# A change to a kernel

A Trainium2 kernel in raw Bass. Each change is traced through the code before it is run; then its result is given, and at the end why.

## The inputs

From the reference program:

~~~python
kernel_name = 'mk_vit_tower_d1_tok_img512_r4_b161ea'
~~~

The reference program's inputs, by name, type and shape:

~~~text
x: float32 [16, 3, 112, 112]
L0_tok_W_patch: float32 [768, 128]
L0_tok_b_patch: float32 [128]
L0_tok_pos_embed: float32 [1, 49, 128]
L0_tok_W_coord: float32 [128, 8]
L0_tok_b_coord: float32 [8]
L0_tok_W_spinor: float32 [128, 4]
L0_tok_b_spinor: float32 [4]
L0_tok_W_embed: float32 [8, 128]
L0_tok_b_embed: float32 [128]
L0_tok_ln_gamma: float32 [128]
L0_tok_ln_beta: float32 [128]
L0_tok_W_out: float32 [128, 128]
L0_tok_b_out: float32 [128]
L0_attn_Wq: float32 [128, 128]
L0_attn_bq: float32 [128]
L0_attn_Wk: float32 [128, 128]
L0_attn_bk: float32 [128]
L0_attn_Wv: float32 [128, 128]
L0_attn_bv: float32 [128]
L0_attn_gn_w: float32 [128]
L0_attn_gn_b: float32 [128]
L0_attn_gamma: float32 []
L0_ffn_Wr: float32 [128, 64]
L0_ffn_sWg: float32 [2, 128, 128]
L0_ffn_sWu: float32 [2, 128, 128]
L0_ffn_sWd: float32 [2, 128, 128]
L0_ffn_Wg: float32 [64, 128, 128]
L0_ffn_Wu: float32 [64, 128, 128]
L0_ffn_Wd: float32 [64, 128, 128]
~~~

## The kernel

This version passes the check below. Parts that the changes do not touch are left out, as marked.

~~~python
from contextlib import ExitStack
import numpy as np
import concourse.bass as bass
from concourse import mybir
ALU = mybir.AluOpType
ACT = mybir.ActivationFunctionType
AX = mybir.AxisListType
F32 = mybir.dt.float32
F32R = mybir.dt.float32r
BATCH, CHANNELS, IMG, PATCH = 16, 3, 112, 16
GRID = IMG // PATCH
SEQ = GRID * GRID
TOKENS = BATCH * SEQ
DIM = 128
PDIM = CHANNELS * PATCH * PATCH
KCHUNKS = PDIM // 128
COORD, SPINOR = 8, 4
# ... lines 18 to 23 stand in the diff
PAIR = 2 * SEQ
PAIRS = TOKENS // PAIR
HALF = TOKENS // 2
QUAD = PAIRS // 2
BITS = 6
SENT = 8
WCOLS = 3 * DIM
STEP = 3
# ... lines 32 to 45 stand in the diff
    keep = same & (diff >= 0)
    cpair = np.zeros((PAIR, PAIR + 2 * BITS * PAIR), np.float32)
    cpair[:, 0:PAIR] = same
    for b in range(BITS):
        bit = (np.maximum(diff, 0) >> b) & 1
        mask = keep if b == 0 else np.ones_like(keep)
        cpair[:, PAIR * (1 + b):PAIR * (2 + b)] = bit * mask
        cpair[:, PAIR * (1 + BITS + b):PAIR * (2 + BITS + b)] = (1 - bit) * mask
    return c128, cpair
def build(nc, patches, w_patch, pos, cols, bias_cs, rows, small_w, embed_w, gamma, c128_d, cpair_d,
          experts_w, out):
    with ExitStack() as ctx:
        def sb(name, shape, dt=F32):
            return ctx.enter_context(nc.sbuf_tensor(name, shape, dt))
        def sem(name):
# ... lines 61 to 67 stand in the diff
        rowv = sb("rowv", [PAIR, 4, DIM])
        smallw = sb("smallw", [128, CS + 4 * DIM + EXPERTS])
# ... lines 70 to 89 stand in the diff
        tB = sb("tB", [128, TOKENS])
# ... lines 91 to 111 stand in the diff
        prob = sb("prob", [PAIR, PAIRS, EXPERTS + SENT])
        gate = sb("gate", [PAIR, PAIRS, EXPERTS])
        repl = v_tok[:, :, :].rearrange("p c n -> p (c n)")[:, 0:PAIRS * (EXPERTS + SENT)].rearrange(
            "p (c n) -> p c n", c=PAIRS)
        top8 = sb("top8", [PAIR, PAIRS, 8])
        r_stat = sb("r_stat", [PAIR, 4, PAIRS])
        x_hi = sb("x_hi", [128, TOKENS], F32R)
        x_lo = sb("x_lo", [128, TOKENS], F32R)
        w_hi = sb("w_hi", [128, STEP, WCOLS], F32R)
        w_lo = sb("w_lo", [128, STEP, WCOLS], F32R)
        gate_bc = sb("gate_bc", [128, STEP, TOKENS])
        weighted = gate_bc[0:PAIR, :, :].rearrange("p a n -> p (a n)")[:, 0:PAIRS * DIM].rearrange("p (c n) -> p c n", c=PAIRS)
        hid_hi = sb("hid_hi", [128, RING, HALF], F32R)
        hid_lo = sb("hid_lo", [128, RING, HALF], F32R)
        ps = ctx.enter_context(nc.psum_tensor("ps", [128, 8, 512], F32))
        def wide(j, b, m=128):
            return ps[0:m, 4 * j + b, 0:HALF]
        def tall(c, b, n=DIM):
            return ps[0:PAIR, 4 * (c // QUAD) + b, (c % QUAD) * n:(c % QUAD + 1) * n]
        def talls(j, b, n=DIM):
            return ps[0:PAIR, 4 * j + b, 0:QUAD * n].rearrange("p (c n) -> p c n", n=n)
        def turned(c, bank, m=128):
            return ps[0:m, bank, (c % QUAD) * PAIR:(c % QUAD + 1) * PAIR]
        def qs(j):
            return slice(j * QUAD, (j + 1) * QUAD)
        def hs(j):
            return slice(j * HALF, (j + 1) * HALF)
# ... lines 139 to 145 stand in the diff
        gates_stored = sem("gates_stored")
        gate_in = [sem(f"gate_in{k}") for k in range(STEP)]
        out_stored = sem("out_stored")
        p_embed = sem("p_embed")
# ... lines 150 to 152 left out
        p_bias = sem("p_bias")
        p_h = sem("p_h")
        p_turn1 = sem("p_turn1")
        p_q = sem("p_q")
        p_k = sem("p_k")
        p_v = sem("p_v")
        p_score = sem("p_score")
        p_attn = sem("p_attn")
        p_gmean = sem("p_gmean")
        p_gvar = sem("p_gvar")
        p_turn2 = sem("p_turn2")
# ... lines 164 to 169 stand in the diff
        a_sq = sem("a_sq")
        a_turn1 = sem("a_turn1")
        a_q = sem("a_q")
        a_k = sem("a_k")
        a_gmean = sem("a_gmean")
        a_gsq = sem("a_gsq")
        a_xhi = sem("a_xhi")
        a_y2T = sem("a_y2T")
# ... lines 178 to 185 stand in the diff
        g_half = sem("g_half")
        v_prep = sem("v_prep")
        v_x = sem("v_x")
        v_cs = sem("v_cs")
# ... lines 190 to 200 stand in the diff
        v_gsum = sem("v_gsum")
        v_cen = sem("v_cen")
# ... lines 203 to 208 stand in the diff
        pool_chain = sem("pool_chain")
        gu_hi_ready = sem("gu_hi_ready")
# ... lines 211 to 215 left out
        silu_ready = sem("silu_ready")
        gated_ready = sem("gated_ready")
# ... lines 218 to 224 stand in the diff
        gu_cols, dn_cols = slice(0, 2 * DIM), slice(2 * DIM, WCOLS)
        def raw(e, cols):
# ... lines 227 to 232 left out
                return
            eng.wait_ge(s, value)
# ... lines 235 to 243 stand in the diff
                    sp.dma_start(smallw[:], small_w).then_inc(in_small, 16)
                    sp.dma_start(embw[:], embed_w).then_inc(in_small, 16)
            sp.dma_start(c128[:], c128_d).then_inc(in_const, 16)
            sp.dma_start(rowv[:], rows.broadcast_to([PAIR, 4, DIM])).then_inc(in_const, 16)
            sp.dma_start(gam[:, 0:1], gamma.broadcast_to([PAIR, 1])).then_inc(in_const, 16)
            sp.dma_start(cpair[:], cpair_d).then_inc(in_const, 16)
            n = ALL_EXPERTS // WLOADS
            for g in range(WLOADS):
                sp.dma_start(raw_w[:, g * n:(g + 1) * n, :], experts_w[:, g * n:(g + 1) * n, :]).then_inc(in_experts, 16)
            def load_gate(e, k):
                sp.dma_start(gate_bc[:, k, :], gates_dram[bass.ds(e, 1), :].broadcast_to([128, TOKENS])).then_inc(gate_in[k], 16)
            for j in range(2):
                sp.wait_ge(v_gateT, j + 1)
                sp.dma_start(gates_dram[SHARED:, hs(j)], gateT[:, hs(j)]).then_inc(gates_stored, 16)
            sp.wait_ge(gates_stored, 32)
            sp.wait_ge(v_h2, 2)
            for e in range(SHARED, STEP):
                load_gate(e, e)
            with sp.Fori(1, ROUNDS) as t:
                for k in range(STEP):
                    sp.wait_ge(gated_ready, UNITS * t - UNITS + 2 * k + 2)
                    load_gate(STEP * t + k, k)
            for j in range(2):
                sp.wait_ge(fin_ready, j + 1)
                sp.dma_start(out[:, hs(j)], tC[:, hs(j)]).then_inc(out_stored, 16)
            sp.wait_ge(out_stored, 32)
        @block.gpsimd
        def _(pool):
            steps = [0]
            def link(ins):
                steps[0] += 1
                ins.then_inc(pool_chain, 1)
                pool.wait_ge(pool_chain, steps[0])
# ... lines 277 to 310 stand in the diff
            def rounds(t, first):
                for u in range(UNITS):
# ... lines 313 to 320 left out
                    nc.gpsimd.tensor_tensor(gated[:, k, :], silu[:, k, :], gate_bc[:, u // 2, hs(u % 2)],
                                            ALU.mult).then_inc(gated_ready, 1)
# ... lines 323 to 325 left out
        @block.scalar
        def _(act):
# ... lines 328 to 366 stand in the diff
                nc.scalar.activation(g_mean[:, j * gh:(j + 1) * gh], ps[0:PAIR, 4 * j, 0:gh], ACT.Copy,
                                     scale=1.0 / (SEQ * HD)).then_inc(a_gmean, 1)
# ... lines 369 to 378 stand in the diff
                copy(x_hi[:, hs(j)], wide(j, 3), a_xhi)
            def router_exp(j):
                act.wait_ge(v_logit, j + 1)
                nc.scalar.activation(prob[:, qs(j), 0:EXPERTS], gate[:, qs(j), :], ACT.Exp).then_inc(a_exp, 1)
            def residual(j):
                act.wait_ge(p_resT, j + 1)
# ... lines 385 to 395 stand in the diff
            def gate_up_hi(e, k):
                at_least(act, up_ready, 2 * e - 2 * STEP + 2)
                nc.scalar.activation(w_hi[:, k, gu_cols], raw(e, gu_cols), ACT.Copy).then_inc(gu_hi_ready, 1)
            def down_hi(e, k):
                at_least(act, down_done, 2 * e - 2 * STEP + 2)
                nc.scalar.activation(w_hi[:, k, dn_cols], raw(e, dn_cols), ACT.Copy).then_inc(dn_hi_ready, 1)
            gate_up_hi(0, 0)
# ... lines 403 to 408 stand in the diff
                at_least(act, down_done, n - RING + 1)
                nc.scalar.activation(hid_hi[:, k, :], ps[:, 2 * k + 1, 0:HALF], ACT.Copy).then_inc(hid_hi_ready, 1)
            def rounds(t, first, final):
                for u in range(UNITS):
# ... lines 413 to 415 left out
                    nc.scalar.activation(silu[:, u % RING, :], ps[:, 2 * (u % RING), 0:HALF], ACT.Silu).then_inc(silu_ready, 1)
# ... lines 417 to 428 left out
        def _(dve):
            steps = [0]
            def link(ins):
                steps[0] += 1
                ins.then_inc(dve_chain, 1)
                dve.wait_ge(dve_chain, steps[0])
# ... lines 435 to 465 stand in the diff
                link(last)
# ... lines 467 to 495 stand in the diff
                dve.wait_ge(p_v, j + 1)
                nc.vector.tensor_tensor(v_tok[:, qs(j), :], talls(j, 2), bv.unsqueeze(1).broadcast_to([PAIR, QUAD, DIM]),
                                        ALU.add).then_inc(v_v, 1)
# ... lines 499 to 509 stand in the diff
            def by_head(ap):
                return ap.rearrange("p c (h d) -> p (c h) d", d=HD)
            def over_head(t, j):
                return t[:, j * gh:(j + 1) * gh].unsqueeze(2).broadcast_to([PAIR, gh, HD])
            def group_sum(j):
                dve.wait_ge(p_attn, QUAD * (j + 1))
                nc.vector.tensor_reduce(g_sum[:, j * gh:(j + 1) * gh], by_head(talls(j, 1)), AX.X,
                                        ALU.add).then_inc(v_gsum, 1)
            def group_center(j):
# ... lines 519 to 527 stand in the diff
                                        AX.X, ALU.add).then_inc(v_gsum, 1)
            def group_var(j):
                dve.wait_ge(p_gvar, j + 1)
# ... lines 531 to 543 stand in the diff
                nc.vector.tensor_tensor(h_tok[:, qs(j), :], h_tok[:, qs(j), :], weighted[:, qs(j), :],
# ... lines 545 to 553 stand in the diff
                                        ALU.subtract).then_inc(v_xlo, 1)
            over_experts = [PAIR, QUAD, EXPERTS]
            def over(i, j):
                return r_stat[:, i, qs(j)].unsqueeze(2).broadcast_to(over_experts)
            def router_max(j):
                dve.wait_ge(p_logit, j + 1)
                link(nc.vector.tensor_reduce(r_stat[:, 0, qs(j)], talls(j, 2, EXPERTS), AX.X, ALU.max))
                nc.vector.tensor_tensor(gate[:, qs(j), :], talls(j, 2, EXPERTS), over(0, j), ALU.subtract).then_inc(v_logit, 1)
            def router_top(j):
                probs = prob[:, qs(j), 0:EXPERTS]
                dve.wait_ge(a_exp, j + 1)
                link(nc.vector.tensor_reduce(r_stat[:, 1, qs(j)], probs, AX.X, ALU.add))
                link(nc.vector.reciprocal(r_stat[:, 2, qs(j)], r_stat[:, 1, qs(j)]))
                dve.wait_ge(g_prep, 1)
                link(nc.vector.tensor_tensor(probs, probs, over(2, j), ALU.mult))
                for c in range(j * QUAD, (j + 1) * QUAD):
                    last = nc.vector.max(top8[:, c, :], prob[:, c, :])
                link(last)
                link(nc.vector.memset(top8[:, qs(j), TOPK:], -1.0))
                for c in range(j * QUAD, (j + 1) * QUAD):
                    last = nc.vector.match_replace(repl[:, c, :], top8[:, c, :], prob[:, c, :], -2.0)
                link(last)
                link(nc.vector.tensor_reduce(r_stat[:, 0, qs(j)], top8[:, qs(j), 0:TOPK], AX.X, ALU.add))
                link(nc.vector.reciprocal(r_stat[:, 3, qs(j)], r_stat[:, 0, qs(j)]))
                link(nc.vector.scalar_tensor_tensor(out=gate[:, qs(j), :], in0=repl[:, qs(j), 0:EXPERTS], scalar=-1.5,
                                                    in1=probs, op0=ALU.is_lt, op1=ALU.mult))
                nc.vector.tensor_tensor(gate[:, qs(j), :], gate[:, qs(j), :], over(3, j), ALU.mult).then_inc(v_gate, 1)
# ... lines 581 to 591 stand in the diff
            group_center(0)
            decayed(QUAD + 2)
            group_squares(0)
# ... lines 595 to 611 stand in the diff
                at_least(dve, up_ready, 2 * e - 2 * STEP + 2)
                nc.vector.tensor_tensor(w_lo[:, k, gu_cols], raw(e, gu_cols), w_hi[:, k, gu_cols].bitcast(F32),
# ... lines 614 to 621 left out
            router_max(1)
            router_top(1)
# ... lines 624 to 629 left out
            def rounds(t, first, final):
                for u in range(UNITS):
# ... lines 632 to 635 left out
                    nc.vector.tensor_tensor(up, up, gated[:, k, :], ALU.mult).then_inc(hid_ready, 1)
# ... lines 637 to 648 left out
            for j in range(2):
                dve.wait_ge(down_done, UNITS * ROUNDS - 1 + j)
                nc.vector.tensor_tensor(tC[:, hs(j)], ps[:, 6 + j, 0:HALF], tA[:, hs(j)], ALU.add).then_inc(fin_ready, 1)
# ... lines 652 to 689 stand in the diff
                pe.wait_ge(a_turn1, j + 1)
                mm(wide(j, 0), w_q, tA[:, hs(j)], start=True, stop=True).then_inc(p_q, 1)
                mm(wide(j, 1), w_k, tA[:, hs(j)], start=True, stop=True).then_inc(p_k, 1)
                for c in range(j * QUAD, (j + 1) * QUAD):
# ... lines 694 to 700 stand in the diff
                    pe.wait_ge(a_k, j + 1)
                for g in range(2):
# ... lines 703 to 714 stand in the diff
                gh = HEADS * QUAD
                pe.wait_ge(v_gsum, n)
                mm(ps[0:PAIR, 4 * j + b, 0:gh], same_image, g_sum[:, j * gh:(j + 1) * gh], start=True, stop=True).then_inc(s, 1)
            def turn_normalised(j):
                pe.wait_ge(v_norm2, j + 1)
                turn(j, 4 * j + 3, n_tok, p_turn2)
            def logits(j):
                pe.wait_ge(a_y2T, j + 1)
                for c in range(j * QUAD, (j + 1) * QUAD):
                    ins = mm(tall(c, 2, EXPERTS), tB[:, pr(c)], w_router, start=True, stop=True)
                ins.then_inc(p_logit, 1)
            def residual(j):
                pe.wait_ge(g_sumres, j + 1)
                turn(j, 4 * j + 1, h_tok, p_resT)
# ... lines 729 to 738 stand in the diff
            scores(QUAD + 2)
            attend(QUAD + 1)
            group_total(2, 0, 2, p_gvar)
            scores(QUAD + 3)
            attend(QUAD + 2)
            attend(QUAD + 3)
# ... lines 745 to 757 left out
            def down(t, u, first, last):
# ... lines 759 to 765 left out
                split_product(ps[:, 6 + u % 2, 0:HALF], w_hi[:, e, 2 * DIM:], w_lo[:, e, 2 * DIM:], hid_hi[:, k, :],
                              hid_lo[:, k, :], first, last).then_inc(down_done, 1)
            def unit(t, u, between):
# ... lines 769 to 773 left out
                split_product(ps[:, 2 * k, 0:HALF], w_hi[:, e, 0:DIM], w_lo[:, e, 0:DIM], x_hi[:, hs(u % 2)],
                              x_lo[:, hs(u % 2)], True, True).then_inc(gate_ready, 1)
# ... lines 776 to 778 left out
                split_product(ps[:, 2 * k + 1, 0:HALF], w_hi[:, e, DIM:2 * DIM], w_lo[:, e, DIM:2 * DIM],
                              x_hi[:, hs(u % 2)], x_lo[:, hs(u % 2)], True, True).then_inc(up_ready, 1)
# ... lines 781 to 793 left out
                down(ROUNDS - 1, u, False, True)
# ... lines 795 to 801 stand in the diff
    a = {k.replace("L0_", ""): np.asarray(v) for k, v in inputs.items()}
    c128, cpair = layout_constants()
    x = a["x"].reshape(BATCH, CHANNELS, GRID, PATCH, GRID, PATCH).transpose(1, 3, 5, 0, 2, 4)
    embed = np.zeros((CS, 2 * DIM), np.float32)
    embed[0:COORD, 0:DIM] = a["tok_W_embed"]
    embed[COORD:, DIM:] = 1.0
# ... lines 808 to 814 stand in the diff
                          a["attn_bk"]], axis=1),
        "bias_cs": np.concatenate([a["tok_b_coord"], a["tok_b_spinor"]])[:, None],
        "rows": np.stack([a["tok_b_out"], a["attn_bv"], a["attn_gn_w"], a["attn_gn_b"]])[None],
        "small_w": np.concatenate([a["tok_W_coord"], a["tok_W_spinor"], a["tok_W_out"], a["attn_Wq"].T, a["attn_Wk"].T,
                                   a["attn_Wv"].T, a["ffn_Wr"]], axis=1),
        "embed_w": embed,
        "gamma": a["attn_gamma"].reshape(1, 1),
        "c128": c128,
        "cpair": cpair,
        "experts_w": np.concatenate(gates_up, axis=2).transpose(1, 0, 2),
# ... lines 825 to 835 left out
~~~

## The check

Each version is built for the chip and then run in the instruction-level simulator with its race detector on. The run must end, and the outputs must be finite and agree with the reference within bounds. A version can fail by a data race, a semaphore race, a deadlock, NaN or inf, wrong values, a read of memory that it has not written, or a refusal by the build. The simulator fills memory that was never written with NaN and refuses most reads of bytes that still belong to an earlier tile.

## Change 1, to the kernel above

~~~diff
--- before.py
+++ after.py
@@ -18,6 +18,8 @@
 CS = COORD + SPINOR
 HEADS = 8
 HD = DIM // HEADS
+TILE_ROWS = 64
+TILE_HEADS = TILE_ROWS // HD
 EXPERTS, SHARED, TOPK = 64, 2, 6
 ALL_EXPERTS = EXPERTS + SHARED
 EPS = 1e-5
@@ -32,14 +34,15 @@
 ROUNDS = ALL_EXPERTS // STEP
 UNITS = 2 * STEP
 RING = 3
+ATTN_BUFS = 3
 LAG = 3
 WLOADS = 6
 def layout_constants():
-    c128 = np.zeros((128, 128 + 128 + HEADS + 1), np.float32)
+    c128 = np.zeros((128, 128 + 128 + TILE_HEADS + 1), np.float32)
     c128[:, 0:128] = np.eye(128)
     c128[:, 128:256] = np.eye(128) - 1.0 / 128
-    c128[:, 256:256 + HEADS] = np.arange(128)[:, None] // HD == np.arange(HEADS)[None, :]
-    c128[:, 256 + HEADS] = 1.0 / 128
+    c128[:, 256:256 + TILE_HEADS] = np.arange(128)[:, None] // HD % TILE_HEADS == np.arange(TILE_HEADS)[None, :]
+    c128[:, 256 + TILE_HEADS] = 1.0 / 128
     tok = np.arange(PAIR)
     same = tok[:, None] // SEQ == tok[None, :] // SEQ
     diff = tok[None, :] - tok[:, None]
@@ -61,7 +64,7 @@
             return ctx.enter_context(nc.semaphore(name))
         gates_dram = nc.dram_tensor("gates_dram", [ALL_EXPERTS, TOKENS], F32, kind="Internal").ap()
         raw_w = sb("raw_w", [128, ALL_EXPERTS, WCOLS])
-        c128 = sb("c128", [128, 256 + HEADS + 1])
+        c128 = sb("c128", [128, 256 + TILE_HEADS + 1])
         cpair = sb("cpair", [PAIR, PAIR * (1 + 2 * BITS)])
         colv = sb("colv", [128, 6])
         csb = sb("csb", [CS, 1])
@@ -70,20 +73,23 @@
         embw = sb("embw", [CS, 2 * DIM])
         posT = sb("posT", [128, SEQ])
         gam = sb("gam", [PAIR, BITS])
+        warm = sb("warm", [1, 1])
         ident = c128[:, 0:128]
         center = c128[:, 128:256]
-        head_mask = c128[:, 256:256 + HEADS]
-        mean_col = c128[:, 256 + HEADS:257 + HEADS]
+        head_mask = c128[:, 256:256 + TILE_HEADS]
+        mean_col = c128[:, 256 + TILE_HEADS:257 + TILE_HEADS]
         same_image = cpair[:, 0:PAIR]
         b_patch, b_embed, ln_gamma, ln_beta, bq, bk = (colv[:, i:i + 1] for i in range(6))
         b_out, bv, gn_w, gn_b = (rowv[:, i, :] for i in range(4))
         w_cs = smallw[:, 0:CS]
         w_out, w_q, w_k, w_v = (smallw[:, CS + i * DIM:CS + (i + 1) * DIM] for i in range(4))
         w_router = smallw[:, CS + 4 * DIM:]
-        big = sb("big", [128, 8 * TOKENS])
-        pat = big[:, 0:KCHUNKS * TOKENS].rearrange("p (k t) -> p k t", k=KCHUNKS)
+        big = sb("big", [128, (TILE_HEADS + ATTN_BUFS) * TOKENS])
+        assert KCHUNKS * TOKENS + PDIM <= (TILE_HEADS + ATTN_BUFS) * TOKENS
+        pat = big[:, 0:KCHUNKS * TOKENS].rearrange("p (j k t) -> p j k t", j=2, k=KCHUNKS)
         wpat = big[:, KCHUNKS * TOKENS:KCHUNKS * TOKENS + PDIM].rearrange("p (k n) -> p k n", k=KCHUNKS)
-        q_blk = big[:, :].rearrange("p (h t) -> p h t", h=HEADS)
+        q_one = big[:, 0:TILE_HEADS * TOKENS].rearrange("p (h t) -> p h t", h=TILE_HEADS)
+        attn = big[0:PAIR, TILE_HEADS * TOKENS:].rearrange("p (r t) -> p r t", r=ATTN_BUFS)
         silu, gated = (big[:, i * RING * HALF:(i + 1) * RING * HALF].rearrange("p (r n) -> p r n", r=RING)
                        for i in range(2))
         tA = sb("tA", [128, TOKENS])
@@ -91,21 +97,21 @@
         tC = sb("tC", [128, TOKENS])
         w_og = sb("w_og", [128, DIM])
         beta_bc = sb("beta_bc", [128, PAIR])
-        bq_mask = sb("bq_mask", [128, HEADS])
+        bq_mask = sb("bq_mask", [128, TILE_HEADS])
         h_tok = sb("h_tok", [PAIR, PAIRS, DIM])
         n_tok = sb("n_tok", [PAIR, PAIRS, DIM])
         v_tok = sb("v_tok", [PAIR, PAIRS, DIM])
         out_bias = sb("out_bias", [PAIR, DIM])
         decay = sb("decay", [PAIR, PAIR])
         dfac = sb("dfac", [PAIR, PAIR])
-        attn = sb("attn", [PAIR, 2, HEADS * PAIR])
-        cs_val, cs_sq = attn[0:CS, 0, :], attn[0:CS, 1, :]
-        gateT = attn[0:EXPERTS, 0, :]
+        narrow = sb("narrow", [EXPERTS, 2, TOKENS])
+        cs_val, cs_sq = narrow[0:CS, 0, :], narrow[0:CS, 1, :]
+        gateT = narrow[:, 0, :]
         stat = sb("stat", [PAIR, PAIRS, 6])
         mv = sb("mv", [PAIR, PAIRS, 2])
         var_eps = sb("var_eps", [PAIR, 3, PAIRS])
         rstd = sb("rstd", [PAIR, 3, PAIRS])
-        half_neg = sb("half_neg", [PAIR, PAIRS])
+        half_neg = sb("half_neg", [PAIR, HEADS * QUAD])
         g_sum = sb("g_sum", [PAIR, HEADS * PAIRS])
         g_mean = sb("g_mean", [PAIR, HEADS * PAIRS])
         g_rstd = sb("g_rstd", [PAIR, HEADS * PAIRS])
@@ -139,7 +145,7 @@
         def pr(c):
             return slice(c * PAIR, (c + 1) * PAIR)
         in_w = sem("in_w")
-        in_patch = [sem(f"in_patch{k}") for k in range(KCHUNKS)]
+        in_patch = [[sem(f"in_patch{j}{p}") for p in range(KCHUNKS // 2)] for j in range(2)]
         in_small = sem("in_small")
         in_const = sem("in_const")
         in_experts = sem("in_experts")
@@ -164,6 +170,7 @@
         p_logit = sem("p_logit")
         p_resT = sem("p_resT")
         p_gateT = sem("p_gateT")
+        a_warm = sem("a_warm")
         a_cs = sem("a_cs")
         a_man = sem("a_man")
         a_bq = sem("a_bq")
@@ -178,8 +185,8 @@
         a_exp = sem("a_exp")
         a_resT = sem("a_resT")
         g_prep = sem("g_prep")
-        g_decay = sem("g_decay")
-        g_pow = sem("g_pow")
+        g_pow = [sem(f"g_pow{i}") for i in range(3)]
+        g_groot = sem("g_groot")
         g_res = sem("g_res")
         g_ones = sem("g_ones")
         g_sumres = sem("g_sumres")
@@ -190,11 +197,11 @@
         v_q = sem("v_q")
         v_h = sem("v_h")
         v_norm2 = sem("v_norm2")
-        v_wt = sem("v_wt")
+        g_wt = sem("g_wt")
         v_enh = sem("v_enh")
         v_xc = sem("v_xc")
         v_bias = sem("v_bias")
-        v_var = sem("v_var")
+        v_var = [sem(f"v_var{i}") for i in range(3)]
         v_norm = sem("v_norm")
         v_v = sem("v_v")
         v_mask = sem("v_mask")
@@ -203,6 +210,8 @@
         v_h2 = sem("v_h2")
         v_xlo = sem("v_xlo")
         v_logit = sem("v_logit")
+        g_gam = sem("g_gam")
+        v_decay = sem("v_decay")
         v_gate = sem("v_gate")
         v_gateT = sem("v_gateT")
         dve_chain = sem("dve_chain")
@@ -218,7 +227,6 @@
         hid_ready = sem("hid_ready")
         hid_hi_ready = sem("hid_hi_ready")
         hid_lo_ready = sem("hid_lo_ready")
-        a_gsd = sem("a_gsd")
         v_gvar = sem("v_gvar")
         down_done = sem("down_done")
         fin_ready = sem("fin_ready")
@@ -235,9 +243,10 @@
         @block.sync
         def _(sp):
             sp.dma_start(wpat, w_patch).then_inc(in_w, 16)
-            for k in range(KCHUNKS):
-                sp.dma_start(pat[:, k, :], patches[:, k, :]).then_inc(in_patch[k], 16)
-                if k == 0:
+            for j in range(2):
+                for p in range(KCHUNKS // 2):
+                    sp.dma_start(pat[:, j, 2 * p:2 * p + 2, :], patches[:, j, 2 * p:2 * p + 2, :]).then_inc(in_patch[j][p], 16)
+                if j == 0:
                     sp.dma_start(colv[:], cols).then_inc(in_small, 16)
                     sp.dma_start(posT[:], pos).then_inc(in_small, 16)
                     sp.dma_start(csb[:], bias_cs).then_inc(in_small, 16)
@@ -277,34 +286,46 @@
             nc.gpsimd.memset(half_neg[:], -0.5).then_inc(g_half, 1)
             nc.gpsimd.memset(prob[:, :, EXPERTS:], -1.0).then_inc(g_prep, 1)
             pool.wait_ge(in_const, 64)
-            for b in range(1, BITS):
+            for b in range(1, BITS - 1):
                 link(nc.gpsimd.tensor_tensor(gam[:, b:b + 1], gam[:, b - 1:b], gam[:, b - 1:b], ALU.mult))
-            for b in range(BITS):
-                bit = cpair[:, PAIR * (1 + b):PAIR * (2 + b)]
-                nbit = cpair[:, PAIR * (1 + BITS + b):PAIR * (2 + BITS + b)]
-                dst = decay[:] if b == 0 else dfac[:]
-                link(nc.gpsimd.tensor_scalar(dst, bit, gam[:, b:b + 1], None, ALU.mult))
-                link(nc.gpsimd.tensor_tensor(dst, dst, nbit, ALU.add))
-                if b:
-                    link(nc.gpsimd.tensor_tensor(decay[:], decay[:], dfac[:], ALU.mult))
+            b = BITS - 1
+            nc.gpsimd.tensor_tensor(gam[:, b:b + 1], gam[:, b - 1:b], gam[:, b - 1:b], ALU.mult).then_inc(g_gam, 1)
             pool.wait_ge(g_half, 1)
-            def inverse_root(n, stage, j):
-                pool.wait_ge(v_var, n)
+            def inverse_root(stage, j):
+                pool.wait_ge(v_var[stage], j + 1)
                 nc.gpsimd.tensor_tensor(rstd[:, stage, qs(j)], var_eps[:, stage, qs(j)], half_neg[:, 0:QUAD],
-                                        ALU.pow).then_inc(g_pow, 1)
-            inverse_root(1, 0, 0)
-            inverse_root(2, 0, 1)
-            inverse_root(3, 1, 0)
-            inverse_root(4, 1, 1)
-            for j in range(2):
+                                        ALU.pow).then_inc(g_pow[stage], 1)
+            gh = HEADS * QUAD
+            def shifted_residual(j):
                 pool.wait_ge(v_norm, j + 1)
                 nc.gpsimd.tensor_tensor(h_tok[:, qs(j), :], h_tok[:, qs(j), :],
                                         gn_b.unsqueeze(1).broadcast_to([PAIR, QUAD, DIM]), ALU.add).then_inc(g_res, 1)
-            for j in range(2):
-                inverse_root(5 + j, 2, j)
+            def group_gain(j):
+                pool.wait_ge(v_cen, j + 1)
+                nc.gpsimd.tensor_tensor(weighted[:, qs(j), :], n_tok[:, qs(j), :],
+                                        gn_w.unsqueeze(1).broadcast_to([PAIR, QUAD, DIM]), ALU.mult).then_inc(g_wt, 1)
+            def group_root(j):
+                pool.wait_ge(v_gvar, j + 1)
+                nc.gpsimd.tensor_tensor(g_rstd[:, j * gh:(j + 1) * gh], g_sum[:, j * gh:(j + 1) * gh], half_neg[:],
+                                        ALU.pow).then_inc(g_groot, 1)
+            def residual_sum(j):
                 pool.wait_ge(v_norm2, j + 1)
                 nc.gpsimd.tensor_tensor(h_tok[:, qs(j), :], h_tok[:, qs(j), :], n_tok[:, qs(j), :],
                                         ALU.add).then_inc(g_sumres, 1)
+            inverse_root(0, 0)
+            inverse_root(1, 0)
+            inverse_root(0, 1)
+            inverse_root(1, 1)
+            shifted_residual(0)
+            shifted_residual(1)
+            group_gain(0)
+            group_root(0)
+            inverse_root(2, 0)
+            group_gain(1)
+            residual_sum(0)
+            group_root(1)
+            inverse_root(2, 1)
+            residual_sum(1)
             pool.wait_ge(v_h2, 2)
             nc.gpsimd.memset(gate_bc[:, 0:SHARED, :], 1.0).then_inc(g_ones, 1)
             pool.wait_ge(g_ones, 1)
@@ -328,39 +349,42 @@
             def copy(out_ap, in_ap, s):
                 nc.scalar.activation(out_ap, in_ap, ACT.Copy).then_inc(s, 1)
             act.wait_ge(in_small, 80)
-            for j in range(2):
+            nc.scalar.activation(warm[:], csb[0:1, :], ACT.Exp).then_inc(a_warm, 1)
+            def spinor_square(j):
                 act.wait_ge(p_cs, j + 1)
                 nc.scalar.activation(cs_sq[:, hs(j)], wide(j, 1, CS), ACT.Square, bias=csb[:, 0:1]).then_inc(a_cs, 1)
-            for j in range(2):
+            def manifold(j):
                 act.wait_ge(p_man, 2 * j + 1)
                 nc.scalar.activation(tB[:, hs(j)], wide(j, 2), ACT.Identity, bias=b_embed).then_inc(a_man, 1)
-            for j in range(2):
+            def centred_square(j):
                 act.wait_ge(p_center, j + 1)
                 act.wait_ge(v_enh, j + 1)
                 nc.scalar.activation(tB[:, hs(j)], wide(j, 0), ACT.Square).then_inc(a_sq, 1)
+            def masked_query(j):
+                act.wait_ge(p_q, j + 1)
+                for h in range(TILE_HEADS // 2):
+                    ins = nc.scalar.activation(q_one[:, h, hs(j)], wide(j, 0), ACT.Identity, bias=bq_mask[:, h:h + 1],
+                                               scale=head_mask[:, h:h + 1])
+                ins.then_inc(a_q, 1)
+            def keys(j):
+                act.wait_ge(p_k, j + 1)
+                nc.scalar.activation(tB[:, hs(j)], wide(j, 1), ACT.Identity, bias=bk).then_inc(a_k, 1)
+            def turned_input(j):
+                act.wait_ge(p_turn1, j + 1)
+                copy(tA[:, hs(j)], wide(j, 3), a_turn1)
+            spinor_square(0)
+            manifold(0)
+            centred_square(0)
+            spinor_square(1)
+            manifold(1)
+            centred_square(1)
             act.wait_ge(in_const, 64)
             nc.scalar.activation(bq_mask[:], head_mask, ACT.Copy, scale=bq).then_inc(a_bq, 1)
             act.wait_ge(a_bq, 1)
-            def masked_query(j, h):
-                nc.scalar.activation(q_blk[:, h, hs(j)], wide(j, 0), ACT.Identity, bias=bq_mask[:, h:h + 1],
-                                     scale=head_mask[:, h:h + 1]).then_inc(a_q, 1)
-            def keys(j):
-                act.wait_ge(p_k, j + 1)
-                nc.scalar.activation(tB[:, hs(j)], wide(j, 1), ACT.Identity, bias=bk).then_inc(a_k, 1)
-            act.wait_ge(p_turn1, 1)
-            copy(tA[:, hs(0)], wide(0, 3), a_turn1)
-            act.wait_ge(p_q, 1)
-            masked_query(0, 0)
-            masked_query(0, 1)
-            keys(0)
-            act.wait_ge(p_turn1, 2)
-            copy(tA[:, hs(1)], wide(1, 3), a_turn1)
-            masked_query(0, 2)
-            masked_query(0, 3)
-            act.wait_ge(p_q, 2)
-            for h in range(HEADS // 2):
-                masked_query(1, h)
-            keys(1)
+            for j in range(2):
+                turned_input(j)
+                masked_query(j)
+                keys(j)
             gh = HEADS * QUAD
             def group_mean(j):
                 act.wait_ge(p_gmean, j + 1)
@@ -369,10 +393,6 @@
             def group_square(j):
                 act.wait_ge(v_cen, j + 1)
                 nc.scalar.activation(v_tok[:, qs(j), :], n_tok[:, qs(j), :], ACT.Square).then_inc(a_gsq, 1)
-            def group_root(j):
-                act.wait_ge(v_gvar, j + 1)
-                nc.scalar.activation(g_mean[:, j * gh:(j + 1) * gh], g_sum[:, j * gh:(j + 1) * gh],
-                                     ACT.Sqrt).then_inc(a_gsd, 1)
             def normalised(j):
                 act.wait_ge(p_turn2, j + 1)
                 copy(tB[:, hs(j)], wide(j, 3), a_y2T)
@@ -385,11 +405,9 @@
                 copy(tA[:, hs(j)], wide(j, 1), a_resT)
             group_mean(0)
             group_square(0)
-            group_root(0)
             normalised(0)
             group_mean(1)
             group_square(1)
-            group_root(1)
             residual(0)
             router_exp(0)
             act.wait_ge(in_experts, 16 * WLOADS)
@@ -403,6 +421,7 @@
             gate_up_hi(1, 1)
             normalised(1)
             router_exp(1)
+            nc.scalar.activation(warm[:], csb[0:1, :], ACT.Silu).then_inc(a_warm, 1)
             residual(1)
             def hidden_hi(n, k):
                 act.wait_ge(hid_ready, n + 1)
@@ -435,31 +454,39 @@
             dve.wait_ge(in_small, 80)
             nc.vector.tensor_scalar(w_og[:], w_out, ln_gamma, None, ALU.mult).then_inc(v_prep, 1)
             nc.vector.tensor_copy(beta_bc[:], ln_beta.broadcast_to([128, PAIR])).then_inc(v_prep, 1)
-            for j in range(2):
+            def embed(j):
                 dve.wait_ge(p_embed, j + 1)
                 nc.vector.scalar_tensor_tensor(
                     out=tA[:, hs(j)].rearrange("p (b s) -> p b s", s=SEQ),
                     in0=wide(j, 0).rearrange("p (b s) -> p b s", s=SEQ), scalar=b_patch,
                     in1=posT[:].unsqueeze(1).broadcast_to([128, BATCH // 2, SEQ]),
                     op0=ALU.add, op1=ALU.add).then_inc(v_x, 1)
-            for j in range(2):
+            def coordinates(j):
                 dve.wait_ge(a_cs, j + 1)
                 nc.vector.tensor_scalar(cs_val[:, hs(j)], wide(j, 1, CS), csb[:, 0:1], None, ALU.add).then_inc(v_cs, 1)
-            for j in range(2):
+            def enhance(j):
                 dve.wait_ge(a_man, j + 1)
                 dve.wait_ge(p_man, 2 * j + 2)
                 link(nc.vector.tensor_tensor(tC[:, hs(j)], wide(j, 3), tB[:, hs(j)], ALU.mult))
                 nc.vector.tensor_tensor(tC[:, hs(j)], tC[:, hs(j)], tA[:, hs(j)], ALU.add).then_inc(v_enh, 1)
-            for j in range(2):
+            def centred(j):
                 dve.wait_ge(a_sq, j + 1)
                 nc.vector.tensor_copy(tA[:, hs(j)], wide(j, 0)).then_inc(v_xc, 1)
-            dve.wait_ge(in_const, 64)
-            dve.wait_ge(p_bias, 1)
-            nc.vector.tensor_tensor(out_bias[:], ps[0:PAIR, 3, 0:DIM], b_out, ALU.add).then_inc(v_bias, 1)
-            for j in range(2):
+            def output_bias():
+                dve.wait_ge(in_const, 64)
+                dve.wait_ge(p_bias, 1)
+                nc.vector.tensor_tensor(out_bias[:], ps[0:PAIR, 3, 0:DIM], b_out, ALU.add).then_inc(v_bias, 1)
+            def enhanced_variance(j):
                 dve.wait_ge(p_h, j + 1)
                 nc.vector.tensor_scalar(var_eps[:, 0, qs(j)], ps[0:PAIR, 4 * j + 2, 0:QUAD], EPS, None,
-                                        ALU.add).then_inc(v_var, 1)
+                                        ALU.add).then_inc(v_var[0], 1)
+            def hidden_state(j):
+                dve.wait_ge(v_bias, 1)
+                dve.wait_ge(g_pow[0], j + 1)
+                for c in range(j * QUAD, (j + 1) * QUAD):
+                    last = nc.vector.scalar_tensor_tensor(out=h_tok[:, c, :], in0=tall(c, 1), scalar=rstd[:, 0, c:c + 1],
+                                                          in1=out_bias[:], op0=ALU.mult, op1=ALU.add)
+                last.then_inc(v_h, 1)
             def row_stats(stage, j):
                 for c in range(j * QUAD, (j + 1) * QUAD):
                     last = nc.vector.bn_stats(stat[:, c, :], h_tok[:, c, :])
@@ -467,29 +494,29 @@
                 for c in range(j * QUAD, (j + 1) * QUAD):
                     last = nc.vector.bn_aggr(mv[:, c, :], stat[:, c, :])
                 link(last)
-                nc.vector.tensor_scalar(var_eps[:, stage, qs(j)], mv[:, qs(j), 1], EPS, None, ALU.add).then_inc(v_var, 1)
+                nc.vector.tensor_scalar(var_eps[:, stage, qs(j)], mv[:, qs(j), 1], EPS, None, ALU.add).then_inc(v_var[stage], 1)
+            def first_stats(j):
+                dve.wait_ge(v_h, j + 1)
+                row_stats(1, j)
             def row_norm(stage, j, s):
+                dve.wait_ge(g_pow[stage], j + 1)
                 for c in range(j * QUAD, (j + 1) * QUAD):
                     last = nc.vector.tensor_scalar(n_tok[:, c, :], h_tok[:, c, :], mv[:, c, 0:1],
                                                    rstd[:, stage, c:c + 1], ALU.subtract, ALU.mult)
                 last.then_inc(s, 1)
-            dve.wait_ge(v_bias, 1)
-            for j in range(2):
-                dve.wait_ge(g_pow, j + 1)
-                for c in range(j * QUAD, (j + 1) * QUAD):
-                    last = nc.vector.scalar_tensor_tensor(out=h_tok[:, c, :], in0=tall(c, 1), scalar=rstd[:, 0, c:c + 1],
-                                                          in1=out_bias[:], op0=ALU.mult, op1=ALU.add)
-                last.then_inc(v_h, 1)
-                dve.wait_ge(v_h, j + 1)
-                row_stats(1, j)
-            for j in range(2):
-                dve.wait_ge(g_pow, 3 + j)
-                row_norm(1, j, v_norm)
+            def decay_matrix():
+                dve.wait_ge(g_gam, 1)
+                for b in range(BITS):
+                    bit = cpair[:, PAIR * (1 + b):PAIR * (2 + b)]
+                    nbit = cpair[:, PAIR * (1 + BITS + b):PAIR * (2 + BITS + b)]
+                    link(nc.vector.scalar_tensor_tensor(out=decay[:] if b == 0 else dfac[:], in0=bit,
+                                                        scalar=gam[:, b:b + 1], in1=nbit, op0=ALU.mult, op1=ALU.add))
+                    if b:
+                        link(nc.vector.tensor_tensor(decay[:], decay[:], dfac[:], ALU.mult))
             def masked_queries(j):
-                dve.wait_ge(a_bq, 1)
-                dve.wait_ge(a_q, HEADS // 2 * (j + 1))
-                for h in range(HEADS // 2, HEADS):
-                    ins = nc.vector.tensor_scalar(q_blk[:, h, hs(j)], wide(j, 0), head_mask[:, h:h + 1],
+                dve.wait_ge(a_q, j + 1)
+                for h in range(TILE_HEADS // 2, TILE_HEADS):
+                    ins = nc.vector.tensor_scalar(q_one[:, h, hs(j)], wide(j, 0), head_mask[:, h:h + 1],
                                                   bq_mask[:, h:h + 1], ALU.mult, ALU.add)
                 ins.then_inc(v_q, 1)
             def values(j):
@@ -499,11 +526,11 @@
             def decayed(c):
                 for g in range(2):
                     dve.wait_ge(p_score, 2 * c + g + 1)
-                    if c >= 2:
-                        dve.wait_ge(p_attn, c - 1)
+                    if c >= ATTN_BUFS:
+                        dve.wait_ge(p_attn, c - ATTN_BUFS + 1)
                     w = HEADS // 2
                     nc.vector.tensor_tensor(
-                        attn[:, c % 2, g * HALF:(g + 1) * HALF].rearrange("p (h q) -> p h q", h=w),
+                        attn[:, c % ATTN_BUFS, g * HALF:(g + 1) * HALF].rearrange("p (h q) -> p h q", h=w),
                         ps[0:PAIR, score_bank(c, g), 0:HALF].rearrange("p (h q) -> p h q", h=w),
                         decay[:].unsqueeze(1).broadcast_to([PAIR, w, PAIR]), ALU.mult).then_inc(v_mask, 1)
             gh = HEADS * QUAD
@@ -519,9 +546,6 @@
                 dve.wait_ge(a_gmean, j + 1)
                 nc.vector.tensor_tensor(by_head(n_tok[:, qs(j), :]), by_head(talls(j, 1)), over_head(g_mean, j),
                                         ALU.subtract).then_inc(v_cen, 1)
-                dve.wait_ge(v_cen, j + 1)
-                nc.vector.tensor_tensor(weighted[:, qs(j), :], n_tok[:, qs(j), :],
-                                        gn_w.unsqueeze(1).broadcast_to([PAIR, QUAD, DIM]), ALU.mult).then_inc(v_wt, 1)
             def group_squares(j):
                 dve.wait_ge(a_gsq, j + 1)
                 nc.vector.tensor_reduce(g_sum[:, j * gh:(j + 1) * gh], by_head(v_tok[:, qs(j), :]),
@@ -531,13 +555,8 @@
                 nc.vector.tensor_scalar(g_sum[:, j * gh:(j + 1) * gh], ps[0:PAIR, 4 * j + 2, 0:gh], 1.0 / (SEQ * HD), EPS,
                                         ALU.mult, ALU.add).then_inc(v_gvar, 1)
             def group_apply(j):
-                v, m, r = (t[:, j * gh:(j + 1) * gh] for t in (g_sum, g_mean, g_rstd))
-                dve.wait_ge(a_gsd, j + 1)
-                link(nc.vector.reciprocal(r, m))
-                link(nc.vector.tensor_tensor(m, r, r, ALU.mult))
-                link(nc.vector.scalar_tensor_tensor(out=m, in0=m, scalar=-0.5, in1=v, op0=ALU.mult, op1=ALU.mult))
-                link(nc.vector.scalar_tensor_tensor(out=r, in0=m, scalar=1.5, in1=r, op0=ALU.add, op1=ALU.mult))
-                dve.wait_ge(v_wt, j + 1)
+                dve.wait_ge(g_groot, j + 1)
+                dve.wait_ge(g_wt, j + 1)
                 dve.wait_ge(g_res, j + 1)
                 link(nc.vector.tensor_tensor(by_head(weighted[:, qs(j), :]), by_head(weighted[:, qs(j), :]),
                                              over_head(g_rstd, j), ALU.mult))
@@ -545,9 +564,6 @@
                                         ALU.add).then_inc(v_h2, 1)
                 dve.wait_ge(v_h2, j + 1)
                 row_stats(2, j)
-            def normalise(j):
-                dve.wait_ge(g_pow, 5 + j)
-                row_norm(2, j, v_norm2)
             def input_lo(j):
                 dve.wait_ge(a_xhi, j + 1)
                 nc.vector.tensor_tensor(x_lo[:, hs(j)], wide(j, 3), x_hi[:, hs(j)].bitcast(F32),
@@ -581,11 +597,30 @@
             def gates_turned(j):
                 dve.wait_ge(p_gateT, j + 1)
                 nc.vector.tensor_copy(gateT[:, hs(j)], ps[0:EXPERTS, GATE_BANKS[j], 0:HALF]).then_inc(v_gateT, 1)
-            for j in range(2):
-                values(j)
-                masked_queries(j)
-            dve.wait_ge(pool_chain, POOL_DECAY)
-            for c in range(QUAD + 1):
+            embed(0)
+            coordinates(0)
+            enhance(0)
+            embed(1)
+            centred(0)
+            coordinates(1)
+            output_bias()
+            enhanced_variance(0)
+            enhance(1)
+            hidden_state(0)
+            centred(1)
+            first_stats(0)
+            enhanced_variance(1)
+            decay_matrix()
+            row_norm(1, 0, v_norm)
+            hidden_state(1)
+            first_stats(1)
+            masked_queries(0)
+            values(0)
+            row_norm(1, 1, v_norm)
+            decayed(0)
+            masked_queries(1)
+            values(1)
+            for c in range(1, QUAD + 1):
                 decayed(c)
             group_sum(0)
             decayed(QUAD + 1)
@@ -595,17 +630,17 @@
             group_var(0)
             decayed(QUAD + 3)
             group_apply(0)
+            row_norm(2, 0, v_norm2)
             group_sum(1)
-            normalise(0)
             group_center(1)
+            input_lo(0)
             group_squares(1)
-            input_lo(0)
+            router_max(0)
             group_var(1)
-            router_max(0)
+            router_top(0)
             group_apply(1)
-            router_top(0)
-            normalise(1)
             gates_turned(0)
+            row_norm(2, 1, v_norm2)
             input_lo(1)
             def gate_up_lo(e, k):
                 dve.wait_ge(gu_hi_ready, e + 1)
@@ -652,38 +687,54 @@
         @block.tensor
         def _(pe):
             mm = nc.tensor.matmul
-            pe.wait_ge(in_w, 16)
-            for k in range(KCHUNKS):
-                pe.wait_ge(in_patch[k], 16)
-                for j in range(2):
-                    ins = mm(wide(j, 0), wpat[:, k, :], pat[:, k, hs(j)], start=(k == 0), stop=(k == KCHUNKS - 1))
-                    if k == KCHUNKS - 1:
-                        ins.then_inc(p_embed, 1)
-            pe.wait_ge(in_small, 80)
-            for j in range(2):
+            def embed(j, k):
+                if k % 2 == 0:
+                    pe.wait_ge(in_patch[j][k // 2], 16)
+                ins = mm(wide(j, 0), wpat[:, k, :], pat[:, j, k, :], start=(k == 0), stop=(k == KCHUNKS - 1))
+                if k == KCHUNKS - 1:
+                    ins.then_inc(p_embed, 1)
+            def coordinates(j):
                 pe.wait_ge(v_x, j + 1)
                 mm(wide(j, 1, CS), w_cs, tA[:, hs(j)], start=True, stop=True).then_inc(p_cs, 1)
-            for j in range(2):
+            def manifold(j):
                 pe.wait_ge(v_cs, j + 1)
                 mm(wide(j, 2), embw[:, 0:DIM], cs_val[:, hs(j)], start=True, stop=True).then_inc(p_man, 1)
                 mm(wide(j, 3), embw[:, DIM:], cs_sq[:, hs(j)], start=True, stop=True).then_inc(p_man, 1)
-            pe.wait_ge(in_const, 64)
-            for j in range(2):
+            def centre(j):
                 pe.wait_ge(v_enh, j + 1)
                 mm(wide(j, 0), center, tC[:, hs(j)], start=True, stop=True).then_inc(p_center, 1)
-            pe.wait_ge(v_prep, 2)
-            mm(ps[0:PAIR, 3, 0:DIM], beta_bc[:], w_out, start=True, stop=True).then_inc(p_bias, 1)
-            for j in range(2):
+            def hidden_state(j):
                 pe.wait_ge(v_xc, j + 1)
                 for c in range(j * QUAD, (j + 1) * QUAD):
                     mm(tall(c, 1), tA[:, pr(c)], w_og[:], start=True, stop=True)
                     ins = mm(ps[0:PAIR, 4 * j + 2, c % QUAD:c % QUAD + 1], tB[:, pr(c)], mean_col, start=True, stop=True)
                 ins.then_inc(p_h, 1)
+            pe.wait_ge(in_w, 16)
+            for k in range(KCHUNKS):
+                embed(0, k)
+            pe.wait_ge(in_small, 80)
+            embed(1, 0)
+            embed(1, 1)
+            coordinates(0)
+            embed(1, 2)
+            embed(1, 3)
+            manifold(0)
+            embed(1, 4)
+            embed(1, 5)
+            pe.wait_ge(in_const, 64)
+            centre(0)
+            pe.wait_ge(v_prep, 2)
+            mm(ps[0:PAIR, 3, 0:DIM], beta_bc[:], w_out, start=True, stop=True).then_inc(p_bias, 1)
+            coordinates(1)
+            hidden_state(0)
+            manifold(1)
+            centre(1)
+            hidden_state(1)
             def turn(j, bank, src, s, m=128):
                 for c in range(j * QUAD, (j + 1) * QUAD):
                     ins = nc.tensor.transpose(turned(c, bank, m), src[:, c, :], ident[0:PAIR, 0:PAIR])
                 ins.then_inc(s, 1)
-            for j in range(2):
+            def attention_inputs(j):
                 pe.wait_ge(v_norm, j + 1)
                 pe.wait_ge(v_bias, 1)
                 turn(j, 4 * j + 3, n_tok, p_turn1)
@@ -694,7 +745,7 @@
                     ins = mm(tall(c, 2), tA[:, pr(c)], w_v, start=True, stop=True)
                 ins.then_inc(p_v, 1)
             def scores(c):
-                j, w = c // QUAD, HEADS // 2
+                j = c // QUAD
                 if c % QUAD == 0:
                     pe.wait_ge(v_v, j + 1)
                     pe.wait_ge(v_q, j + 1)
@@ -703,12 +754,13 @@
                     i = 2 * (c % QUAD) + g
                     if i >= 3:
                         pe.wait_ge(v_mask, 2 * QUAD * j + i - 2)
-                    mm(ps[0:PAIR, score_bank(c, g), 0:HALF], tB[:, pr(c)], q_blk[:, g * w:(g + 1) * w, pr(c)],
-                       start=True, stop=True).then_inc(p_score, 1)
+                    tile = slice(g * TILE_ROWS, (g + 1) * TILE_ROWS)
+                    mm(ps[0:PAIR, score_bank(c, g), 0:HALF], tB[tile, pr(c)], q_one[tile, :, pr(c)], start=True,
+                       stop=True).then_inc(p_score, 1)
             def attend(c):
                 pe.wait_ge(v_mask, 2 * c + 2)
                 for h in range(HEADS):
-                    ins = mm(tall(c, 1)[:, h * HD:(h + 1) * HD], attn[:, c % 2, h * PAIR:(h + 1) * PAIR],
+                    ins = mm(tall(c, 1)[:, h * HD:(h + 1) * HD], attn[:, c % ATTN_BUFS, h * PAIR:(h + 1) * PAIR],
                              v_tok[:, c, h * HD:(h + 1) * HD], start=True, stop=True)
                 ins.then_inc(p_attn, 1)
             def group_total(n, j, b, s):
@@ -729,10 +781,12 @@
             def gates(j):
                 pe.wait_ge(v_gate, j + 1)
                 turn(j, GATE_BANKS[j], gate, p_gateT, EXPERTS)
-            for c in range(QUAD + 1):
+            attention_inputs(0)
+            scores(0)
+            attention_inputs(1)
+            for c in range(1, QUAD + 1):
                 scores(c)
-                if c:
-                    attend(c - 1)
+                attend(c - 1)
             scores(QUAD + 1)
             group_total(1, 0, 0, p_gmean)
             attend(QUAD)
@@ -795,7 +849,6 @@
 GATE_BANKS = (0, 7)
 def score_bank(c, g):
     return 4 * (c // QUAD) + (3, 0, 2)[(2 * (c % QUAD) + g) % 3]
-POOL_DECAY = (BITS - 1) + 2 + 3 * (BITS - 1)
 def kernel(**inputs):
     import concourse.bacc as bacc
     from concourse.bass_utils import run_bass_kernel_spmd
@@ -808,7 +861,7 @@
     gates_up = [np.concatenate([a["ffn_sWg"], a["ffn_Wg"]]), np.concatenate([a["ffn_sWu"], a["ffn_Wu"]]),
                 np.concatenate([a["ffn_sWd"], a["ffn_Wd"]])]
     arrays = {
-        "patches": x.reshape(KCHUNKS, 128, TOKENS).transpose(1, 0, 2),
+        "patches": x.reshape(KCHUNKS, 128, 2, HALF).transpose(1, 2, 0, 3),
         "w_patch": a["tok_W_patch"].reshape(KCHUNKS, 128, DIM).transpose(1, 0, 2),
         "pos": a["tok_pos_embed"][0].T,
         "cols": np.stack([a["tok_b_patch"], a["tok_b_embed"], a["tok_ln_gamma"], a["tok_ln_beta"], a["attn_bq"],
~~~

### Trace

1. Hunks in order:
- Constants: `TILE_ROWS`=64, `TILE_HEADS`=4, `ATTN_BUFS`=3; `c128` is 4 columns narrower and its mask becomes modulo 4.
- `big` holds 7·784 columns: `q_one` (0..3136) and `attn` (3136..5488). `pat` gains a half index j. `warm` is new.
- `narrow` replaces the old `attn` as home of `cs_val`, `cs_sq`, `gateT`. `half_neg` grows to 32 columns.
- Semaphores: `in_patch[j][p]`, lists `g_pow` and `v_var`, `g_groot`, `g_wt`, `g_gam`, `a_warm`; `a_gsd` goes.
- SP: patches loaded by half in chunk pairs.
- Pool: decay loop removed; group gain, group root and reordered roots added.
- ACT: warm activations, halves interleaved, `group_root` removed.
- DVE: order rewritten, decay moved in, Newton steps removed.
- PE: halves interleaved, scores on 64-row tiles.
- Host: `patches` layout changed; `POOL_DECAY` removed.

2. Sizes. TOKENS=784, HALF=392, PAIR=98, PAIRS=8, QUAD=4. The assert needs 4704+768=5472 ≤ 5488, true. `big` shrinks by 784 columns and `narrow` equals the old `attn` in bytes per partition, so SBUF use falls. `silu` and `gated` end at column 2352.

3. Loads. Each DMA moves `[128, 2, 392]`. The host array is reshape(6,128,2,392).transpose(1,2,0,3) = [128,2,6,392], matching `pat`. The five small loads sit under `if j == 0` after the inner loop, giving exactly 80. PE `embed(j,k)` waits on `in_patch[j][k // 2]` at even k, and the pair covers odd k. The `embed(1,...)` accumulation is in bank 4; the interleaved `coordinates(0)` and `manifold(0)` use banks 1, 2, 3, so no start flag clears an open group.

4. Does the interleaved front end form a cycle?
- PE `coordinates(0)` needs `v_x` 1, from DVE `embed(0)` after `p_embed` 1.
- PE `manifold(0)` needs `v_cs` 1, from DVE after `a_cs` 1, from ACT after `p_cs` 1. Both copies of bank 1 are serial through `a_cs`.
- DVE `enhance(0)` needs `a_man` 1 and `p_man` 2.
- DVE `embed(1)` needs `p_embed` 2, issued before `centre(0)`.
- `centred(0)` needs `a_sq` 1, from `centre(0)`.
- DVE `coordinates(1)` needs `a_cs` 2, from PE `coordinates(1)`, which precedes PE `hidden_state(0)`.
- `enhanced_variance(0)` needs `p_h` 1, available after `v_xc` 1.
- `enhance(1)` needs `p_man` 4, from PE `manifold(1)` after `v_cs` 2.
- `centred(1)` needs `centre(1)`, which needs `v_enh` 2.
Every producer stands earlier, so no cycle.

5. PSUM reuse there. The bias matmul writes bank 3 after `centre(0)` has waited `v_enh` 1, which follows the DVE read of bank 3. PE `hidden_state(0)` overwrites banks 1 and 2 after `v_xc` 1; their ACT and DVE readers precede that on the chain. `turn(0, 3, ...)` waits `v_bias`. Closed.

6. Roots. Pool order is (0,0), (1,0), (0,1), (1,1). DVE supplies `enhanced_variance(0)`, `first_stats(0)`, `enhanced_variance(1)`, `first_stats(1)` in that order. DVE `hidden_state(0)` waits `g_pow[0]` 1, `row_norm(1, 0, v_norm)` waits `g_pow[1]` 1, and `hidden_state(1)` waits `g_pow[0]` 2. Each stage owns its semaphore, so no count is met by another stage.

7. Decay. Is every `gam` column ready on DVE? Columns 1..4 are linked on Pool and column 5 raises `g_gam`; column 0 and `cpair` come under `in_const`, waited in `output_bias`. All DVE steps are linked, so `decay` is complete before `decayed(0)`. Removing the `POOL_DECAY` wait loses nothing; `v_decay` has no printed waiter.

8. Row tiles. Is the head split right? `p // 16 % 4 == h` picks head h in rows 0..63 and head h+4 in rows 64..127. Score g multiplies `tB[tile]` by `q_one[tile, :, pr(c)]`, 64 × 4·98 = 392 columns, heads 4g..4g+3. Both operands start at 0 or 64, legal row positions by the Trainium skill's TensorE page.
The PSUM page warns that different row tiles must not write one bank together. Banks follow 3, 0, 2, 3, ...: i=0 (rows 0) and i=3 (rows 64) share bank 3, but i=3 waits `v_mask` ≥ 1, raised after the read of i=0. At c=7, i=7 waits `v_mask` ≥ 8+5=13. Neighbouring scores are in different banks, so this closes.

9. `q_one` writers. ACT writes h=0,1 and raises `a_q` once per half; DVE waits `a_q` j+1, then writes h=2,3. PE waits `v_q` j+1, covering both. DVE's `a_bq` is implied because ACT waits `a_bq` first. The underlying `pat` reads are earlier on PE than `p_q`, and TensorE matmuls complete in order.

10. `attn` ring. `decayed(3)` reuses slot 0 and waits `p_attn` ≥ 1, after `attend(0)`; `decayed(7)` reuses slot 1 and waits 5, after `attend(4)`. Slot 2 lies on `wpat`, whose last read precedes every score. PE runs `scores(0)`, `attention_inputs(1)`, `scores(1)`, `attend(0)`. The second needs `v_norm` 2, from `row_norm(1, 1, v_norm)`, which stands after `values(0)` and before `decayed(0)`. No cycle.

11. Group norm. Pool `group_gain(j)` reads `n_tok` after `v_cen`; `group_apply` waits `g_wt`, so `row_norm(2, j)` cannot overwrite `n_tok` early. `a_gsq`, waited in `group_squares`, covers ACT's read. `g_rstd` = `g_sum`^-0.5 has all 32 exponents filled, and `g_groot` gates its use. `weighted` lies in `gate_bc`, which Pool fills and SP loads only after `v_h2` 2.

12. Tail order. Pool runs gain(0), root(0), inverse_root(2,0), gain(1), residual_sum(0), root(1). DVE runs `group_apply(0)`, `row_norm(2, 0)`, `group_sum(1)`, `group_center(1)`; each Pool wait is met in turn. `router_top(0)` needs ACT `router_exp(0)`, after `residual(0)`, after `g_sumres` 1: available. `repl` for j=0 covers flat columns 0..287 of `v_tok`, already reduced.
Does `gates_turned(0)` before `row_norm(2, 1, v_norm2)` deadlock? It would if PE issued `turn_normalised(1)` before `gates(0)`. Those PE calls are left out, so this stays open. `v_gate` 1 does come from `router_top(0)`, earlier than both.

13. `warm`. Two ACT writes of one cell, `a_warm` not waited on in the printed lines. Between them ACT waits `a_bq`, raised by a later instruction of the strict FIFO. Its input `csb` follows `in_small` 80. Closed.

14. No printed line yields a fault. The riskiest new access is the pair of row-tiled scores sharing banks, closed by `pe.wait_ge(v_mask, 2 * QUAD * j + i - 2)`. The remaining doubt is a deadlock from the unseen PE tail order. The forecast is a pass.

Verdict before the run: it passes the check (chance of passing: 81 in 100).

### Result

The version passed the check.

## Why change 1 passed

A near version failed with a data race:

~~~text
PsumBankConflict: PSUM bank conflict (core 0): PE WRITE(ps) and the earlier PE WRITE(ps) both use PSUM bank 3, partitions 0-31, and nothing orders them: the earlier instruction is PE instruction #48 and engine PE is only synchronized with PE instructions through #47. PSUM collision: two Tensor Engine matmuls from different row tiles (stationary operands at SBUF partitions 0 and 32, tiling mode 32x128) write the same PSUM bank quadrant (partitions 0-97 and 0-97) without ordering. The PE array runs different row tiles of one tiling mode concurrently; on trn2 this is NRT error 1004 (PSUM_COLLISION) at 4 or more fp32 columns per matmul and silently wrong sums at 1-2 columns.
[cut]
~~~

From that version to this one (the hunks that bear on the fault; 9 others are left out):

~~~diff
--- before.py
+++ after.py
@@ -748,9 +755,7 @@
                     if i >= 3:
                         pe.wait_ge(v_mask, 2 * QUAD * j + i - 2)
-                    for i in range(2):
-                        rows_ = slice((2 * g + i) * 2 * HD, (2 * g + i + 1) * 2 * HD)
-                        ins = mm(ps[0:PAIR, score_bank(c, g), i * 2 * PAIR:(i + 1) * 2 * PAIR], tB[rows_, pr(c)],
-                                 q_par[rows_, :, pr(c)], start=True, stop=True)
-                    ins.then_inc(p_score, 1)
+                    tile = slice(g * TILE_ROWS, (g + 1) * TILE_ROWS)
+                    mm(ps[0:PAIR, score_bank(c, g), 0:HALF], tB[tile, pr(c)], q_one[tile, :, pr(c)], start=True,
+                       stop=True).then_inc(p_score, 1)
             def attend(c):
                 pe.wait_ge(v_mask, 2 * c + 2)
~~~

The place where this could most easily break is the score matmuls, which now use part of the PE array's rows. The deciding rule comes from the PSUM skill page and the message alike: TensorE writes from different row tiles of one tiling mode into one bank and quadrant must be ordered, since such row tiles run concurrently and issue order is not enough.

The near version put two matmuls into each `score_bank(c, g)`, with `rows_` 32 partitions each and no wait between them. The message reports stationary operands at partitions 0 and 32, bank 3, mode 32x128. That is likely the first pair of `scores(0)`, since `score_bank(0, 0)` is 3. Their column halves were disjoint, but the clash is by bank and quadrant.

The passing version issues one matmul per bank, `tB[tile, pr(c)], q_one[tile, :, pr(c)]`, with 64 rows and 4·98 = 392 columns. Tiles at 0 and 64 still alternate, but adjacent scores use different banks of the cycle 3, 0, 2. The other row tile returns to bank 3 at i = 3, where `pe.wait_ge(v_mask, 2 * QUAD * j + i - 2)` asks for 1. DVE raises that after waiting `p_score` and reading the bank, so the earlier write has completed. In this version a four-head mask per 64-row tile keeps the heads separate; the near version's mask lines are not shown.

On a chip. No chip run of this version is shown, and a pass in the simulator leaves that open.

The trace in hindsight. The forecast was right. Step 8 decided it: it cited the row-tile warning, recounted the banks (i = 0 and i = 3 share bank 3) and closed them with the `v_mask` wait; the counts 1 and 13 recompute correctly. The ring counts of step 10 also hold: `decayed(7)` uses slot 1 and waits 5, and slot 2 starts at column 4704, on `wpat`. Step 12 left open whether PE issues `gates(0)` before `turn_normalised(1)`, because those calls are left out; the pass settles that there is no deadlock in the simulated run. Step 14 carried the same doubt and named the right riskiest access.

To carry over. When matmuls are split into row tiles, list every pair from different row tiles of one tiling mode that writes one PSUM bank and quadrant, and find a completion wait or an explicit drain between them; disjoint columns and PE issue order do not suffice.
